# A change to a kernel

A Trainium2 kernel in raw Bass. Each change is traced through the code before it is run; then its result is given, and at the end why.

## The inputs

From the reference program:

~~~python
kernel_name = 'mk_vit_tower_d2_tok_img1024_r4_121459'
~~~

The reference program's inputs, by name, type and shape:

~~~text
x: float32 [16, 3, 96, 96]
L0_tok_W: float32 [256, 768]
L0_tok_b: float32 [256]
L0_tok_cls_token: float32 [1, 1, 256]
L0_tok_pos_enc: float32 [1, 37, 256]
L0_attn_w_up: float32 [1024, 256]
L0_attn_conv_w: float32 [512, 1, 4]
L0_attn_conv_b: float32 [512]
L0_attn_w_q: float32 [128, 4, 4]
L0_attn_w_k: float32 [128, 4, 4]
L0_attn_w_v: float32 [128, 4, 4]
L0_attn_w_ig: float32 [4, 1536]
L0_attn_b_ig: float32 [4]
L0_attn_w_fg: float32 [4, 1536]
L0_attn_b_fg: float32 [4]
L0_attn_ln_w: float32 [4, 128]
L0_attn_skip: float32 [512]
L0_attn_w_down: float32 [256, 512]
L0_ffn_router_w: float32 [256, 64]
L0_ffn_shared_gate_w: float32 [256, 128]
L0_ffn_shared_up_w: float32 [256, 128]
L0_ffn_shared_down_w: float32 [128, 256]
L0_ffn_expert_gate_k: float32 [64, 256, 128]
L0_ffn_expert_up_k: float32 [64, 256, 128]
L0_ffn_expert_down_k: float32 [64, 128, 256]
L1_attn_Wq: float32 [256, 256]
L1_attn_bq: float32 [256]
L1_attn_Wk: float32 [256, 256]
L1_attn_bk: float32 [256]
L1_attn_Wv: float32 [256, 256]
L1_attn_bv: float32 [256]
L1_attn_Wo: float32 [256, 256]
L1_ffn_w1: float32 [1024, 256]
L1_ffn_conv_w: float32 [1024, 1, 3]
L1_ffn_conv_b: float32 [1024]
L1_ffn_w2: float32 [256, 1024]
~~~

## The kernel

This version passes the check below. Parts that the changes do not touch are left out, as marked.

~~~python
from contextlib import ExitStack
import concourse.bass as bass
from concourse import mybir
F32 = mybir.dt.float32
F16 = mybir.dt.float16
BF16 = mybir.dt.bfloat16
ALU = mybir.AluOpType
ACT = mybir.ActivationFunctionType
AX = mybir.AxisListType.X
B, PATCHES, POS = 16, 36, 37
T = B * POS
HB = B // 2
HT = HB * POS
G, GT = B // 2, 2 * POS
D, DC = 256, 2
TOK_K = 6
INNER_C = 4
DH = 128
CONV = 4
E = 64
WE = 768
H1, HD1 = 16, 16
H1C = 8
SPILL = 64
PTW = 112
QH = 9
FC = 8
PARTS = ((0, 0), (0, 1), (1, 0))
MAGIC = 1.5 * 2.0 ** 23
NEG = -1.0e30
QK_SCALE = float(DH) ** -0.5
COLS = {}
# ... lines 33 to 38 left out
NCOLS = _n
def vit_tower(nc: bass.Bass, patches, tok_w, pos, cols, w_up, blocks, blocks_t, w_gates, w_down,
              w_router, w_shared, w_experts, l1_w, rope, ffn_w1, ffn_w2, out):
    with ExitStack() as ctx:
        def sb(name, shape, dt=F32):
            return ctx.enter_context(nc.sbuf_tensor(name, shape, dt))
        def sem(name):
            return ctx.enter_context(nc.semaphore(name))
        bank = [ctx.enter_context(nc.psum_tensor(f"bank{i}", [128, 512], F32)) for i in range(8)]
# ... lines 48 to 53 left out
        wdn = sb("wdn", [128, INNER_C, D])
# ... lines 55 to 61 left out
        ones = sb("ones", [128, 128])
# ... lines 63 to 67 left out
        restart_add = sb("restart_add", [INNER_C, B, POS])
        magic_col = sb("magic_col", [128, 1])
        eps_col = sb("eps_col", [128, 1])
        h = sb("h", [128, DC, T])
        xn = sb("xn", [128, DC, T])
        sq = sb("sq", [128, DC, T])
        rstd = sb("rstd", [128, T])
        root_warm = sb("root_warm", [128, 4])
        posb = sb("posb", [128, DC, POS])
        cls0 = sb("cls0", [128, DC])
        w1q = sb("w1q", [128, DC, 1024], BF16)
        w2q = sb("w2q", [128, FC, D], BF16)
        wabs = sb("wabs", [128, 2])
        wscale = sb("wscale", [128, 2])
        wmean = sb("wmean", [128, 2])
        arena = sb("arena", [128, 24064])
        where = [0]
        def take(n, start=None):
            if start is not None:
                where[0] = start
            a = where[0]
            where[0] += n
            assert where[0] <= 24064, where
            return arena[:, a:a + n]
        xm = take(INNER_C * T, 0).rearrange("p (c t) -> p c t", c=INNER_C)
        zs = take(INNER_C * T).rearrange("p (c t) -> p c t", c=INNER_C)
        xc = take(INNER_C * T).rearrange("p (c t) -> p c t", c=INNER_C)
        bd = take(12 * 128).rearrange("p (n m) -> p n m", n=12)
        bd_t = take(12 * 128).rearrange("p (n m) -> p n m", n=12)
        hst = take(INNER_C * T).rearrange("p (c t) -> p c t", c=INNER_C)
        q_hl = hst.rearrange("p c t -> p (c t)").bitcast(F16)
        k_hl = take(INNER_C * T + SPILL // 2).bitcast(F16)
        cacc = k_hl.bitcast(F32)[:, 0:INNER_C * T].rearrange("p (c t) -> p c t", c=INNER_C)
        v = take(G * 512).bitcast(F16).rearrange("p (w g m) -> p w g m", w=2, g=G)
        hraw = take(G * 512).rearrange("p (g m) -> p g m", g=G)
        lf = hraw.rearrange("p g m -> p (g m)")[0:INNER_C, 0:4 * T].rearrange("p (n t) -> p n t", n=4)
        patch_sb = arena[:, where[0] - G * 1024:where[0] - G * 1024 + TOK_K * B * PATCHES].rearrange(
            "p (k t) -> p k t", k=TOK_K)
        tokw = arena[:, where[0] - G * 1024 + TOK_K * B * PATCHES:
                     where[0] - G * 1024 + TOK_K * B * PATCHES + TOK_K * D].rearrange("p (k m) -> p k m", k=TOK_K)
        wraw1 = sb("wraw1", [128, DC, 1024])
        wraw2 = wup[:, :, :].rearrange("p a b -> p (a b)").rearrange("p (k m) -> p k m", k=FC)
# ... lines 110 to 143 left out
        gts = sb("gts", [64, T])
        arow = sb("arow", [INNER_C, T])
        rrow = sb("rrow", [INNER_C, 2, T])
        a3 = sb("a3", [96, T + SPILL], BF16)
        m3 = sb("m3", [96, T], BF16)
# ... lines 149 to 151 left out
        mrow = sb("mrow", [INNER_C, T])
        lcum = sb("lcum", [INNER_C, T])
# ... lines 154 to 160 left out
        stat = sb("stat", [GT, G * INNER_C, 6])
        mv = sb("mv", [GT, G * INNER_C, 2])
        tiny = sb("tiny", [GT, 6, G * INNER_C])
# ... lines 164 to 171 left out
        def col(name, i=0, rows=slice(0, 128)):
            a = COLS[name][0] + i
            return colp[rows, a:a + 1]
# ... lines 175 to 178 left out
        ld_bit = sem("ld_bit")
# ... lines 180 to 182 left out
        vec_step = sem("vec_step")
        act_step = sem("act_step")
        wscaled, wmean_done, wq_done = sem("wscaled"), sem("wmean_done"), sem("wq_done")
        wabs_done = sem("wabs_done")
        wmean_mm = sem("wmean_mm")
        bd_done = sem("bd_done")
        tok_mm = sem("tok_mm")
# ... lines 190 to 193 left out
        up_mm, xm_done, zs_done = sem("up_mm"), sem("xm_done"), sem("zs_done")
        conv_first, conv_done, xc_ready = sem("conv_first"), sem("conv_done"), sem("xc_ready")
        qk_mm, qkhi_done, qklo_done = sem("qk_mm"), sem("qkhi_done"), sem("qklo_done")
        gates_mm, gts_done = sem("gates_mm"), sem("gts_done")
        v_mm, v_done, vlo_done = sem("v_mm"), sem("v_done"), sem("vlo_done")
        absf_done, lnf_done, arow_done = sem("absf_done"), sem("lnf_done"), sem("arow_done")
        nrow_in, nrow_done, floor_mm = sem("nrow_in"), sem("nrow_done"), sem("floor_mm")
        s_mm, e_mm, d_done, c_done, c_split = sem("s_mm"), sem("e_mm"), sem("d_done"), sem("c_done"), sem("c_split")
        hv_mm, hraw_done, hstat_done = sem("hv_mm"), sem("hraw_done"), sem("hstat_done")
        hvar_done, hstd_done, hn_done = sem("hvar_done"), sem("hstd_done"), sem("hn_done")
        skip_done, ht_mm, hst_done, down0_mm = sem("skip_done"), sem("ht_mm"), sem("hst_done"), sem("down0_mm")
# ... lines 205 to 226 left out
        def half(x, c, hf):
            return x[:, c, hf * HT:(hf + 1) * HT]
        def images(ap):
            return ap.rearrange("p (b t) -> p b t", t=POS)
        LOOPS = E // 4 - 1
# ... lines 232 to 260 left out
        def _(pool):
            steps = [0]
            def link(ins):
                steps[0] += 1
                ins.then_inc(pool_step, 1)
                pool.wait_ge(pool_step, steps[0])
            def select(x, compare, fill, base, pattern, by, source=None):
                return pool.affine_select(out=x, in_=x if source is None else source, compare_op=compare, fill=fill,
                                          base=base, pattern=pattern, channel_multiplier=by)
# ... lines 270 to 295 left out
            link(pool.memset(restart_add[:, :, 0:1], NEG))
            pool.drain().then_inc(consts, 2)
            pool.wait_ge(ld_attn, 80)
            for dst, src in ((bd_t, blk_t), (bd, blk)):
                pool.tensor_tensor(dst.rearrange("p n (a b) -> p n a b", b=4),
                                   src[:, :, :].unsqueeze(2).broadcast_to([128, 12, 32, 4]),
                                   in_block[:, :].unsqueeze(1).unsqueeze(3).broadcast_to([128, 12, 32, 4]),
                                   ALU.mult).then_inc(bd_done, 1)
            for i, (raw, ints) in enumerate(((wraw1, w1q), (wraw2, w2q))):
                pool.wait_ge(wscaled, i + 1)
                link(pool.tensor_scalar(raw[:, :, :], raw[:, :, :], MAGIC, 1.0, ALU.subtract, ALU.min))
                pool.tensor_scalar(ints[:, :, :], raw[:, :, :], -1.0, None, ALU.max).then_inc(wq_done, 1)
            def split_low(w, slot, n):
                pool.wait_ge(whi_done, n + 1)
                pool.tensor_tensor(wlo[:, slot, :], w, whi[:, slot, :], ALU.subtract).then_inc(wlo_done, 1)
            split_low(shared_w[:, :], 3, 0)
            for e in range(3):
# ... lines 313 to 319 left out
        def _(pe):
            def layer_norm(n):
                for hf in range(2):
                    pe.wait_ge(h_ready, 4 * n + 2 * hf + 2)
                    for c in range(DC):
                        mm = pe.matmul(bank[4 + hf][:, 0:HT], mean_w[:, :], half(h, c, hf), start=c == 0, stop=c == DC - 1)
                    mm.then_inc(ln_mean, 1)
                for hf in range(2):
                    pe.wait_ge(ln_sq, 2 * n + hf + 1)
                    for c in range(DC):
                        mm = pe.matmul(bank[6 + hf][:, 0:HT], mean_w[:, :], half(sq, c, hf), start=c == 0, stop=c == DC - 1)
                    mm.then_inc(ln_var, 1)
# ... lines 332 to 344 left out
            for n in range(16):
# ... lines 346 to 348 left out
                if n >= 4:
                    pe.wait_ge((xm_done, zs_done)[n % 2], n // 2 - 1)
                for k in range(DC):
                    mm = pe.matmul(bank[n % 4][:, 0:HT], wup[:, k, m * 128:(m + 1) * 128], half(xn, k, hf),
# ... lines 353 to 363 left out
            pe.wait_ge(xm_done, 8)
            pe.wait_ge(zs_done, 8)
            for n in range(8):
                g = n
                b2 = 5 + n % 2
                if n >= 2:
                    pe.wait_ge(vlo_done, n - 1)
                for c in range(INNER_C):
                    mm = pe.matmul(bank[b2][0:GT, c * DH:(c + 1) * DH], xm[:, c, g * GT:(g + 1) * GT],
                                   bd[:, 8 + c, :], start=True, stop=True)
                mm.then_inc(v_mm, 1)
            for n in range(16):
                c, hf, kind = n // 4, (n // 2) % 2, n % 2
# ... lines 377 to 379 left out
                pe.matmul(bank[n % 4][:, 0:HT], bd[:, 4 * kind + c, :], half(xc, c, hf),
                          start=True, stop=True).then_inc(qk_mm, 1)
            pe.wait_ge(geff_done, 1)
            pe.wait_ge(vlo_done, 8)
            for hf in range(2):
                for c in range(INNER_C):
                    pe.matmul(bank[4 + hf][0:64, 0:HT], geff[:, c, :], half(xc, c, hf), start=c == 0, stop=False)
                for c in range(INNER_C):
                    mm = pe.matmul(bank[4 + hf][0:64, 0:HT], geff[:, 4 + c, :],
                                   half(xm, c, hf), start=False, stop=c == INNER_C - 1)
                mm.then_inc(gates_mm, 1)
            def scores(g):
                if g == 0:
                    pe.wait_ge(qklo_done, 16)
                if g >= 2:
                    pe.wait_ge(c_done, g - 1)
                tok = slice(g * GT, (g + 1) * GT)
                for c in range(INNER_C):
                    for i, (kw, qw) in enumerate(PARTS):
                        k_at = (kw * INNER_C + c) * T + g * GT
                        q_at = (qw * INNER_C + c) * T + g * GT
                        mm = pe.matmul(bank[g % 2][:, c * GT:(c + 1) * GT], k_hl[:, k_at:k_at + 128],
                                       q_hl[:, q_at:q_at + GT], start=i == 0, stop=i == 2)
                mm.then_inc(s_mm, 1)
                if g == 0:
                    pe.wait_ge(arow_done, 1)
                dst = bank[2 + g % 2]
                pe.matmul(dst[:, 0:INNER_C * GT], a3[0:68, g * GT:g * GT + 128], sel3[0:68, :, 0:GT], start=True, stop=False)
                for c in range(INNER_C):
                    pe.matmul(dst[:, c * GT:(c + 1) * GT], sel3[0:68, c, :], m3[0:68, tok], start=False, stop=False)
                pe.matmul(dst[:, 0:INNER_C * GT], ident_b[:, :], causal[:, :, :],
                          start=False, stop=True).then_inc(e_mm, 1)
            pe.wait_ge(consts, 2)
            scores(0)
            for g in range(G):
                if g + 1 < G:
                    scores(g + 1)
                if g == 0:
                    pe.wait_ge(nrow_done, 1)
                    for gg in range(G):
                        mm = pe.matmul(bank[7][0:GT, gg * INNER_C:(gg + 1) * INNER_C], nrow[:, gg * GT:(gg + 1) * GT],
                                       ident[0:INNER_C, 0:INNER_C], start=True, stop=True)
                    mm.then_inc(floor_mm, 1)
                    pe.wait_ge(gts_done, 2)
                pe.wait_ge(c_split, g + 1)
                if g >= 2:
                    pe.wait_ge(hstat_done, g - 1)
                    pe.wait_ge(hraw_done, g - 1)
                for c in range(INNER_C):
# ... lines 429 to 433 left out
                        mm = pe.matmul(bank[4 + g % 2][:, c * DH:(c + 1) * DH], (high, low)[cw],
                                       v[0:GT, vw, g, c * DH:(c + 1) * DH], start=i == 0, stop=i == 2)
                mm.then_inc(hv_mm, 1)
            pe.wait_ge(wabs_done, 2)
            pe.matmul(bank[3][:, 0:2], ones[:, :], wabs[:, :], start=True, stop=True).then_inc(wmean_mm, 1)
            for g in range(G):
                pe.wait_ge(hn_done, g + 1)
                if g >= 2:
                    pe.wait_ge(hst_done, g - 1)
                for c in range(INNER_C):
                    mm = pe.transpose(bank[g % 2][:, c * GT:(c + 1) * GT], hraw[0:GT, g, c * DH:(c + 1) * DH],
                                      ident[0:GT, 0:GT])
                mm.then_inc(ht_mm, 1)
            for hf in range(2):
                if hf == 0:
                    pe.wait_ge(hst_done, G)
                for m in range(DC):
                    for k in range(INNER_C):
                        mm = pe.matmul(bank[2 * hf + m][:, 0:HT], wdn[:, k, m * 128:(m + 1) * 128], half(hst, k, hf),
                                       start=k == 0, stop=k == INNER_C - 1)
                    mm.then_inc(down0_mm, 1)
            layer_norm(1)
            pe.wait_ge(ld_ffn, 32)
# ... lines 457 to 462 left out
            def into_hidden(dst, slot, at, hf, done):
                n = 0
                for k in range(DC):
                    w_at = slice(at + k * 128, at + (k + 1) * 128)
                    for w, x in ((whi, xhi), (whi, xlo), (wlo, xhi)):
                        mm = pe.matmul(dst[:, 0:HT], w[:, slot, w_at], half(x, k, hf), start=n == 0, stop=n == 5)
                        n += 1
                mm.then_inc(done, 1)
            def down(slot, hf, n, last=False):
                pe.wait_ge(alo_done, n + 1)
                s = hf
                for m in range(DC):
                    w_at = slice(512 + m * 128, 512 + (m + 1) * 128)
                    for i, (w, x) in enumerate(((whi, ahi), (whi, alo), (wlo, ahi))):
                        mm = pe.matmul(bank[2 * hf + m][:, 0:HT], w[:, slot, w_at], x[:, s, :],
                                       start=False, stop=last and i == 2, skip_group_check=True)
                mm.then_inc(down_mm, 1)
# ... lines 480 to 548 left out
            U = 3 * POS
# ... lines 550 to 565 left out
            def turn(b):
                pe.wait_ge(p_done, b // 2 + 1)
                if b >= 2:
                    pe.wait_ge(pt_done, b - 1)
                for u in range(6):
                    mm = pe.transpose(bank[2 + b % 2][0:2 * POS, 56 * u:56 * (u + 1)].bitcast(F16)[:, 0:U],
                                      ph[0:U, (b // 2) % 2, (b % 2) * 6 + u, :, :].rearrange("p w t -> p (w t)"),
                                      ident_h[0:U, 0:U])
                mm.then_inc(pt_mm, 1)
# ... lines 575 to 647 left out
        def _(a):
            def layer_norm(n):
                a.activation(root_warm[:, n:n + 1], eps_col[:, :], ACT.Sqrt)
                for hf in range(2):
                    a.wait_ge(ln_cent, 2 * n + hf + 1)
                    a.activation(sq[:, :, hf * HT:(hf + 1) * HT], xn[:, :, hf * HT:(hf + 1) * HT], ACT.Square).then_inc(ln_sq, 1)
                for hf in range(2):
                    a.wait_ge(ln_var, 2 * n + hf + 1)
                    a.activation(rstd[:, hf * HT:(hf + 1) * HT], bank[6 + hf][:, 0:HT], ACT.Sqrt,
                                 bias=eps_col[:, :]).then_inc(ln_std, 1)
            a.wait_ge(consts, 1)
            layer_norm(0)
            for n in range(8):
                a.wait_ge(up_mm, 2 * n + 2)
                hf, c = n // 4, n % 4
                a.activation(half(zs, c, hf), bank[(2 * n + 1) % 4][:, 0:HT], ACT.Silu).then_inc(zs_done, 1)
            for c in range(INNER_C):
                a.wait_ge(xm_done, 5 + c)
                a.activation(cacc[:, c, :], xm[:, c, :], ACT.Identity, bias=col("conv_b", c),
                             scale=col("conv_w", c * CONV + CONV - 1)).then_inc(conv_first, 1)
            for c in range(INNER_C):
                a.wait_ge(conv_done, c + 1)
                a.activation(xc[:, c, :], cacc[:, c, :], ACT.Silu).then_inc(xc_ready, 1)
            for g in range(G):
                a.wait_ge(v_mm, g + 1)
                if g == 0:
                    a.wait_ge(tok_mm, 4)
                a.activation(v[0:GT, 0, g, :], bank[5 + g % 2][0:GT, :], ACT.Copy).then_inc(v_done, 1)
            for n in range(16):
                c, hf, kind = n // 4, (n // 2) % 2, n % 2
                a.wait_ge(qk_mm, n + 1)
                at = c * T + hf * HT
                if kind:
                    a.activation(k_hl[:, at:at + HT], bank[n % 4][:, 0:HT], ACT.Copy).then_inc(qkhi_done, 1)
                else:
                    a.activation(q_hl[:, at:at + HT], bank[n % 4][:, 0:HT], ACT.Copy, scale=QK_SCALE).then_inc(qkhi_done, 1)
            a.wait_ge(absf_done, 1)
            a.activation(lf[:, 1, :], lf[:, 0, :], ACT.Exp, scale=-1.0).then_inc(act_step, 1)
            a.wait_ge(act_step, 1)
            a.activation(lf[:, 1, :], lf[:, 1, :], ACT.Ln, bias=ones[0:INNER_C, 0:1]).then_inc(lnf_done, 1)
            a.wait_ge(nrow_in, 1)
            a.activation(nrow[:, :], nrow[:, :], ACT.Exp, scale=-1.0).then_inc(nrow_done, 1)
            def decay(g):
                a.wait_ge(e_mm, g + 1)
                if g >= 2:
                    a.wait_ge(c_done, g - 1)
                a.activation(dmat[:, g % 2, :, :], bank[2 + g % 2][0:GT, 0:INNER_C * GT], ACT.Exp).then_inc(d_done, 1)
            decay(0)
            for g in range(G):
                if g + 1 < G:
                    decay(g + 1)
                a.wait_ge(hstat_done, g + 1)
                a.activation(hraw[0:GT, g, :], bank[4 + g % 2][0:GT, :], ACT.Copy).then_inc(hraw_done, 1)
            for c in range(INNER_C):
                a.activation(xc[:, c, :], xc[:, c, :], ACT.Copy, scale=col("skip", c)).then_inc(skip_done, 1)
            a.wait_ge(ld_bit, 64)
            for i, (raw, free) in enumerate(((wraw1, k_hl), (wraw2, q_hl))):
                a.activation(free[:, 0:2048], raw[:, :, :].rearrange("p a b -> p (a b)"), ACT.Abs,
                             accum_out=wabs[:, i:i + 1]).then_inc(wabs_done, 1)
            a.wait_ge(hvar_done, 1)
            a.activation(tiny[:, 3, :], tiny[:, 2, :], ACT.Sqrt, bias=eps_col[0:GT, :]).then_inc(hstd_done, 1)
            a.wait_ge(wmean_done, 1)
            for i, raw in enumerate((wraw1, wraw2)):
                a.activation(raw[:, :, :], raw[:, :, :], ACT.Identity, bias=magic_col[:, :],
                             scale=wscale[:, i:i + 1]).then_inc(wscaled, 1)
            layer_norm(1)
            a.wait_ge(ld_ffn, 32)
            a.activation(whi[:, 3, :], shared_w[:, :], ACT.Copy).then_inc(whi_done, 1)
            for hf in range(2):
                a.wait_ge(xn_ready, 2 + hf + 1)
                a.activation(xhi[:, :, hf * HT:(hf + 1) * HT], xn[:, :, hf * HT:(hf + 1) * HT], ACT.Copy).then_inc(xhi_done, 1)
            a.wait_ge(route_mm, 1)
            a.activation(aff[:, :, :].rearrange("p g e -> p (g e)"), bank[7][0:GT, :], ACT.Sigmoid).then_inc(aff_done, 1)
            def split_high(slot, reads):
                a.activation(whi[:, slot, :], stage[:, slot, :], ACT.Copy).then_inc(whi_done, 1)
            for e in range(3):
                if e % 2 == 0:
                    a.wait_ge(ld_stage[e // 2], 16)
                split_high(e, e)
            def silu(b, s, n):
                a.wait_ge(gate_mm, n + 1)
                a.activation(sg[:, s, :], b[:, 0:HT], ACT.Silu).then_inc(silu_done, 1)
# ... lines 730 to 766 left out
            U = 3 * POS
            def exps(n):
                a.wait_ge(sc_sub, n + 1)
                a.activation(pr[0:U, n % 2, :, :], pr[0:U, n % 2, :, :], ACT.Exp, scale=1.0 / 16.0).then_inc(sc_exp, 1)
            def outputs(b):
                a.wait_ge(pv_mm, b + 1)
                a.activation(otok[0:POS, b, :], bank[4 + b % 2][0:POS, 0:D], ACT.Copy).then_inc(ot_done, 1)
# ... lines 774 to 802 left out
        def _(d):
            steps = [0]
            def link(ins):
                steps[0] += 1
                ins.then_inc(vec_step, 1)
                d.wait_ge(vec_step, steps[0])
            def magnitude(out, x):
                return d.scalar_tensor_tensor(out=out, in0=x, scalar=-1.0, in1=x, op0=ALU.mult, op1=ALU.max)
            def layer_norm(n):
                for hf in range(2):
                    tok = slice(hf * HT, (hf + 1) * HT)
                    d.wait_ge(h_ready, 4 * n + 2 * hf + 2)
                    d.wait_ge(ln_mean, 2 * n + hf + 1)
                    d.tensor_tensor(xn[:, :, tok], h[:, :, tok],
                                    bank[4 + hf][:, 0:HT].unsqueeze(1).broadcast_to([128, DC, HT]), ALU.subtract).then_inc(ln_cent, 1)
                for hf in range(2):
                    tok = slice(hf * HT, (hf + 1) * HT)
                    d.wait_ge(ln_std, 2 * n + hf + 1)
                    link(d.reciprocal(rstd[:, tok], rstd[:, tok]))
                    d.tensor_tensor(xn[:, :, tok], xn[:, :, tok],
                                    rstd[:, tok].unsqueeze(1).broadcast_to([128, DC, HT]), ALU.mult).then_inc(xn_ready, 1)
            def add_to_h(banks, done, first):
                for hf in range(2):
                    for m in range(DC):
                        d.wait_ge(done, first + 2 * hf + m + 1)
                        d.tensor_tensor(half(h, m, hf), half(h, m, hf), banks[2 * hf + m][:, 0:HT], ALU.add).then_inc(h_ready, 1)
# ... lines 829 to 841 left out
            for n in range(8):
                hf, c = n // 4, n % 4
                d.wait_ge(up_mm, 2 * n + 1)
                d.tensor_copy(half(xm, c, hf), bank[(2 * n) % 4][:, 0:HT]).then_inc(xm_done, 1)
            d.wait_ge(geff_mm, 1)
            d.tensor_copy(geff[:, :, :].rearrange("p a b -> p (a b)"), bank[4][:, :]).then_inc(geff_done, 1)
# ... lines 848 to 854 left out
                    if back < CONV - 1:
                        link(ins)
                ins.then_inc(conv_done, 1)
            for n in range(G):
                d.wait_ge(v_done, n + 1)
                d.tensor_tensor(v[0:GT, 1, n, :], bank[5 + n % 2][0:GT, :], v[0:GT, 0, n, :], ALU.subtract).then_inc(vlo_done, 1)
            for n in range(16):
                c, hf, kind = n // 4, (n // 2) % 2, n % 2
                d.wait_ge(qkhi_done, n + 1)
                hi, lo = c * T + hf * HT, (INNER_C + c) * T + hf * HT
                if kind:
                    d.tensor_tensor(k_hl[:, lo:lo + HT], bank[n % 4][:, 0:HT], k_hl[:, hi:hi + HT], ALU.subtract).then_inc(qklo_done, 1)
                else:
                    d.scalar_tensor_tensor(out=q_hl[:, lo:lo + HT], in0=bank[n % 4][:, 0:HT], scalar=QK_SCALE,
                                           in1=q_hl[:, hi:hi + HT], op0=ALU.mult, op1=ALU.subtract).then_inc(qklo_done, 1)
            d.memset(k_hl[:, 2 * INNER_C * T:2 * INNER_C * T + SPILL], 0.0)
            for hf in range(2):
                d.wait_ge(gates_mm, hf + 1)
                d.tensor_scalar(gts[:, hf * HT:(hf + 1) * HT], bank[4 + hf][0:64, 0:HT], col("gate_b", 0, slice(0, 64)),
                                None, ALU.add).then_inc(gts_done, 1)
            d.wait_ge(gts_done, 2)
            d.tensor_scalar(lf[:, 2, :], gts[32:32 + INNER_C, :], 0.0, None, ALU.min)
            magnitude(lf[:, 0, :], gts[32:32 + INNER_C, :]).then_inc(absf_done, 1)
            d.wait_ge(lnf_done, 1)
            link(d.tensor_tensor(lf[:, 3, :], lf[:, 2, :], lf[:, 1, :], ALU.subtract))
            d.wait_ge(consts, 2)
            link(d.tensor_tensor_scan(lcum[:, :], restart_mul[:, :, :].rearrange("p b t -> p (b t)"), lf[:, 3, :], 0.0,
                                      ALU.mult, ALU.add))
            link(d.tensor_tensor(arow[:, :], gts[0:INNER_C, :], lcum[:, :], ALU.subtract))
            link(d.tensor_tensor_scan(mrow[:, :], restart_add[:, :, :].rearrange("p b t -> p (b t)"), arow[:, :], NEG,
                                      ALU.add, ALU.max))
            d.tensor_tensor(nrow[:, :], mrow[:, :], lcum[:, :], ALU.add).then_inc(nrow_in, 1)
            link(d.tensor_scalar(mrow[:, :], mrow[:, :], -1.0, None, ALU.mult))
            rows = ((arow, a3), (mrow, m3))
            for x, parts in rows:
                ins = d.tensor_copy(parts[0:INNER_C, 0:T], x[:, :])
            link(ins)
            for i, (x, parts) in enumerate(rows):
                ins = d.tensor_tensor(rrow[:, i, :], x[:, :], parts[0:INNER_C, 0:T], ALU.subtract)
            link(ins)
            for i, (x, parts) in enumerate(rows):
                ins = d.tensor_copy(parts[32:32 + INNER_C, 0:T], rrow[:, i, :])
            link(ins)
            for i, (x, parts) in enumerate(rows):
                link(d.tensor_copy(x[:, :], parts[32:32 + INNER_C, 0:T]))
                ins = d.tensor_tensor(parts[64:64 + INNER_C, 0:T], rrow[:, i, :], x[:, :], ALU.subtract)
            ins.then_inc(arow_done, 1)
            def weights(g):
                d.wait_ge(d_done, g + 1)
                d.wait_ge(s_mm, g + 1)
                d.tensor_tensor(cmat[:, g % 2, :], bank[g % 2][0:GT, 0:INNER_C * GT],
                                dmat[:, g % 2, :, :].rearrange("p c s -> p (c s)"), ALU.mult).then_inc(c_done, 1)
                d.wait_ge(c_done, g + 1)
                if g >= 2:
                    d.wait_ge(hv_mm, g - 1)
                high, low = (c_hl[:, g % 2, w, 0:INNER_C * GT] for w in range(2))
                link(d.tensor_copy(high, cmat[:, g % 2, :]))
                d.tensor_tensor(low, cmat[:, g % 2, :], high, ALU.subtract).then_inc(c_split, 1)
            weights(0)
            for g in range(G):
                if g + 1 < G:
                    weights(g + 1)
                d.wait_ge(hv_mm, g + 1)
                for c in range(INNER_C):
                    ins = d.bn_stats(stat[:, g * INNER_C + c, :], bank[4 + g % 2][0:GT, c * DH:(c + 1) * DH])
                ins.then_inc(hstat_done, 1)
            d.wait_ge(hstat_done, G)
            for n in range(G * INNER_C):
                ins = d.bn_aggr(mv[:, n, :], stat[:, n, :])
            d.wait_ge(floor_mm, 1)
            d.tensor_copy(floor_t[:, :], bank[7][0:GT, 0:G * INNER_C])
            link(d.tensor_copy(csum[:, :], bank[6][0:GT, 0:G * INNER_C]))
# ... lines 927 to 930 left out
            link(d.tensor_tensor(tiny[:, 1, :], tiny[:, 0, :], tiny[:, 0, :], ALU.mult))
            d.tensor_tensor(tiny[:, 2, :], tiny[:, 1, :], mv[:, :, 1], ALU.mult).then_inc(hvar_done, 1)
            d.wait_ge(hstd_done, 1)
            link(d.reciprocal(tiny[:, 4, :], tiny[:, 3, :]))
            link(d.tensor_tensor(tiny[:, 5, :], tiny[:, 4, :], tiny[:, 0, :], ALU.mult))
            d.wait_ge(hraw_done, G)
            for g in range(G):
                for c in range(INNER_C):
                    n = g * INNER_C + c
                    ins = d.tensor_scalar(hraw[0:GT, g, c * DH:(c + 1) * DH], hraw[0:GT, g, c * DH:(c + 1) * DH],
                                          mv[:, n, 0:1], tiny[:, 5, n:n + 1], ALU.subtract, ALU.mult)
                ins.then_inc(hn_done, 1)
            d.wait_ge(wmean_mm, 1)
            link(d.tensor_scalar(wmean[:, :], bank[3][:, 0:2], 1.0 / (D * 1024), 1e-5, ALU.mult, ALU.max))
            d.reciprocal(wscale[:, :], wmean[:, :]).then_inc(wmean_done, 1)
            d.wait_ge(skip_done, INNER_C)
            for g in range(G):
                d.wait_ge(ht_mm, g + 1)
                tok = slice(g * GT, (g + 1) * GT)
                for c in range(INNER_C):
                    ins = d.scalar_tensor_tensor(out=hst[:, c, tok], in0=bank[g % 2][:, c * GT:(c + 1) * GT],
                                                 scalar=col("ln_w", c), in1=xc[:, c, tok], op0=ALU.mult, op1=ALU.add)
                link(ins)
                d.tensor_tensor(hst[:, :, tok], hst[:, :, tok], zs[:, :, tok], ALU.mult).then_inc(hst_done, 1)
            add_to_h(bank[0:4], down0_mm, 0)
            layer_norm(1)
            for hf in range(2):
                tok = slice(hf * HT, (hf + 1) * HT)
                d.wait_ge(xhi_done, hf + 1)
                d.tensor_tensor(xlo[:, :, tok], xn[:, :, tok], xhi[:, :, tok], ALU.subtract).then_inc(xlo_done, 1)
            d.wait_ge(aff_done, 1)
            for g in range(G):
# ... lines 963 to 993 left out
            def four_experts(it):
                for j in range(4):
                    for hf in range(2):
                        r = 3 * (2 * j + hf)
                        hidden(bank[4 + (r + 1) % 4], bank[4 + (r + 2) % 4], hf, it * 8 + (2 * j + hf + 2))
# ... lines 999 to 1006 left out
            def low_part(n):
                hf, qk, m = n // 4, n // 2 % 2, n % 2
                hl = (q1_hl, k1_hl)[qk]
                d.wait_ge(rope_hi, n + 1)
                d.tensor_tensor(half(hl[:, 1], m, hf), rsum[:, n % 2, :], half(hl[:, 0], m, hf), ALU.subtract).then_inc(rope_done, 1)
# ... lines 1012 to 1041 left out
            U = 3 * POS
            def scores_of(n):
                return bank[n % 2][0:U, 0:12 * POS].rearrange("p (n t) -> p n t", t=POS)
            def subtract_max(n):
                d.wait_ge(sc_mm, n + 1)
                link(d.tensor_reduce(smx[0:U, n % 2, 0, :], scores_of(n), AX, ALU.max))
                d.tensor_tensor(pr[0:U, n % 2, :, :], scores_of(n),
                                smx[0:U, n % 2, 0, :].unsqueeze(2).broadcast_to([U, 12, POS]), ALU.subtract).then_inc(sc_sub, 1)
            def v1_low(n):
                d.wait_ge(v1hi_done, n + 1)
                d.tensor_tensor(v1[0:POS, 1, 2 * n:2 * n + 2, :], bank[4 + n % 2][0:POS, :].rearrange("p (b m) -> p b m", b=2),
                                v1[0:POS, 0, 2 * n:2 * n + 2, :], ALU.subtract).then_inc(v1lo_done, 1)
# ... lines 1054 to 1072 left out
            def token_scales(n):
                for i in range(2):
                    if i == 0:
                        d.wait_ge(amaxt_mm, n + 1)
                    ins = d.tensor_reduce(tmx[:, 4 * i:4 * i + 4], bank[4 + i][0:GT, :].rearrange("p (g f) -> p g f", g=4), AX, ALU.max)
                link(ins)
                link(d.tensor_scalar(tmx[:, :], tmx[:, :], 1e-5, None, ALU.max))
                link(d.reciprocal(tsc[:, 0, :], tmx[:, :]))
                d.tensor_scalar(tsc[:, 1, :], tmx[:, :], 1.0 / 127.0, None, ALU.mult)
                d.tensor_scalar(tsc[:, 0, :], tsc[:, 0, :], 127.0, None, ALU.mult).then_inc(tsc_done, 1)
                d.wait_ge(tsct_mm, n + 1)
                d.tensor_copy(tscT[:, :], bank[6][0:2 * G, 0:GT]).then_inc(tsct_done, 1)
            def inverse_scales(n):
                d.wait_ge(bc_mm, 2 * n + 2)
                for i in range(2):
                    ins = d.tensor_scalar(binv[:, i * HT:(i + 1) * HT], bank[6 + i][:, 0:HT], wmean[:, n:n + 1], None, ALU.mult)
                ins.then_inc(bc_done, 1)
            def quantize(dst, src, hf, done, by):
                n = src.shape[1]
                link(d.tensor_tensor(src, src, bank[4 + hf][:, 0:HT].unsqueeze(1).broadcast_to([128, n, HT]), ALU.mult))
                link(d.tensor_scalar(src, src, 127.0, -128.0, ALU.min, ALU.max))
                d.tensor_scalar(dst, src, MAGIC, MAGIC, ALU.add, ALU.subtract).then_inc(done, by)
# ... lines 1095 to 1142 left out
def _kmajor(w):
    k, m = w.shape
    return w.reshape(k // 128, 128, m).transpose(1, 0, 2)
def _columns(v):
    return v.reshape(-1, 128).T
def _rope_tables():
    import numpy as np
    freqs = np.float32(10000.0) ** (-np.arange(0, HD1, 2).astype(np.float32) / np.float32(HD1))
    ang = np.arange(POS, dtype=np.float32)[None, :] * freqs[:, None].astype(np.float32)
    f = (np.arange(128) % HD1) // 2
    sign = np.where(np.arange(128) % 2 == 0, -1.0, 1.0).astype(np.float32)[:, None]
    return np.stack([np.cos(ang)[f], np.sin(ang)[f] * sign], axis=1).astype(np.float32)
# ... lines 1155 to 1172 left out
    def expert(gate, up, down):
        n = gate.shape[0]
        rows = [w.reshape(n, 2, 128, 128).transpose(0, 2, 1, 3).reshape(n, 128, 256) for w in (gate, up)]
        return np.concatenate([*rows, down], axis=2)
# ... lines 1177 to 1187 left out
def kernel(**inputs):
    import numpy as np
    import concourse.bacc as bacc
    from concourse.bass_utils import run_bass_kernel_spmd
    nc = bacc.Bacc("TRN2", target_bir_lowering=False, num_devices=1)
    arrays = {k: np.ascontiguousarray(v) for k, v in _layouts({k: np.asarray(v) for k, v in inputs.items()}).items()}
    args = {k: nc.dram_tensor(k, v.shape, mybir.dt.from_np(v.dtype), kind="ExternalInput").ap() for k, v in arrays.items()}
    out = nc.dram_tensor("out", (128, DC, T), F32, kind="ExternalOutput").ap()
    vit_tower(nc, out=out, **args)
    r = run_bass_kernel_spmd(nc, [arrays], core_ids=[0])
    return r.results[0]["out"].transpose(2, 1, 0).reshape(B, POS, D)
~~~

## The check

Each version is built for the chip and then run in the instruction-level simulator with its race detector on. The run must end, and the outputs must be finite and agree with the reference within bounds. A version can fail by a data race, a semaphore race, a deadlock, NaN or inf, wrong values, a read of memory that it has not written, or a refusal by the build. The simulator fills memory that was never written with NaN and refuses most reads of bytes that still belong to an earlier tile.

## Change 1, to the kernel above

~~~diff
--- before.py
+++ after.py
@@ -72,7 +72,7 @@
         xn = sb("xn", [128, DC, T])
         sq = sb("sq", [128, DC, T])
         rstd = sb("rstd", [128, T])
-        root_warm = sb("root_warm", [128, 4])
+        root_warm = sb("root_warm", [128, 5])
         posb = sb("posb", [128, DC, POS])
         cls0 = sb("cls0", [128, DC])
         w1q = sb("w1q", [128, DC, 1024], BF16)
@@ -101,6 +101,7 @@
         v = take(G * 512).bitcast(F16).rearrange("p (w g m) -> p w g m", w=2, g=G)
         hraw = take(G * 512).rearrange("p (g m) -> p g m", g=G)
         lf = hraw.rearrange("p g m -> p (g m)")[0:INNER_C, 0:4 * T].rearrange("p (n t) -> p n t", n=4)
+        mid = lf[:, 0, :].bitcast(BF16).rearrange("p (n t) -> p n t", n=2)
         patch_sb = arena[:, where[0] - G * 1024:where[0] - G * 1024 + TOK_K * B * PATCHES].rearrange(
             "p (k t) -> p k t", k=TOK_K)
         tokw = arena[:, where[0] - G * 1024 + TOK_K * B * PATCHES:
@@ -197,6 +198,9 @@
         gates_mm, gts_done = sem("gates_mm"), sem("gts_done")
         v_mm, v_done, vlo_done = sem("v_mm"), sem("v_done"), sem("vlo_done")
         absf_done, lnf_done, arow_done = sem("absf_done"), sem("lnf_done"), sem("arow_done")
+        hcoef_done, hnv_done = sem("hcoef_done"), sem("hnv_done")
+        arow_in, mrow_in, gate_hi, gate_rest, gate_mid, mid_placed = (
+            sem("arow_in"), sem("mrow_in"), sem("gate_hi"), sem("gate_rest"), sem("gate_mid"), sem("mid_placed"))
         nrow_in, nrow_done, floor_mm = sem("nrow_in"), sem("nrow_done"), sem("floor_mm")
         s_mm, e_mm, d_done, c_done, c_split = sem("s_mm"), sem("e_mm"), sem("d_done"), sem("c_done"), sem("c_split")
         hv_mm, hraw_done, hstat_done = sem("hv_mm"), sem("hraw_done"), sem("hstat_done")
@@ -301,6 +305,13 @@
                                    src[:, :, :].unsqueeze(2).broadcast_to([128, 12, 32, 4]),
                                    in_block[:, :].unsqueeze(1).unsqueeze(3).broadcast_to([128, 12, 32, 4]),
                                    ALU.mult).then_inc(bd_done, 1)
+            pool.wait_ge(zs_done, 8)
+            pool.wait_ge(qk_mm, 16)
+            pool.wait_ge(gates_mm, 2)
+            for c in range(INNER_C):
+                link(pool.tensor_scalar(xc[:, c, :], xc[:, c, :], col("skip", c), None, ALU.mult))
+                link(pool.tensor_tensor(xc[:, c, :], xc[:, c, :], zs[:, c, :], ALU.mult))
+                pool.tensor_scalar(zs[:, c, :], zs[:, c, :], col("ln_w", c), None, ALU.mult).then_inc(skip_done, 1)
             for i, (raw, ints) in enumerate(((wraw1, w1q), (wraw2, w2q))):
                 pool.wait_ge(wscaled, i + 1)
                 link(pool.tensor_scalar(raw[:, :, :], raw[:, :, :], MAGIC, 1.0, ALU.subtract, ALU.min))
@@ -365,9 +376,9 @@
             pe.wait_ge(zs_done, 8)
             for n in range(8):
                 g = n
-                b2 = 5 + n % 2
-                if n >= 2:
-                    pe.wait_ge(vlo_done, n - 1)
+                b2 = 5 + n % 3
+                if n >= 3:
+                    pe.wait_ge(vlo_done, n - 2)
                 for c in range(INNER_C):
                     mm = pe.matmul(bank[b2][0:GT, c * DH:(c + 1) * DH], xm[:, c, g * GT:(g + 1) * GT],
                                    bd[:, 8 + c, :], start=True, stop=True)
@@ -402,7 +413,10 @@
                                        q_hl[:, q_at:q_at + GT], start=i == 0, stop=i == 2)
                 mm.then_inc(s_mm, 1)
                 if g == 0:
-                    pe.wait_ge(arow_done, 1)
+                    pe.wait_ge(wabs_done, 2)
+                    pe.matmul(bank[7][:, 64:66], ones[:, :], wabs[:, :], start=True, stop=True).then_inc(wmean_mm, 1)
+                    pe.wait_ge(arow_done, 2)
+                    pe.wait_ge(mid_placed, 2)
                 dst = bank[2 + g % 2]
                 pe.matmul(dst[:, 0:INNER_C * GT], a3[0:68, g * GT:g * GT + 128], sel3[0:68, :, 0:GT], start=True, stop=False)
                 for c in range(INNER_C):
@@ -416,6 +430,7 @@
                     scores(g + 1)
                 if g == 0:
                     pe.wait_ge(nrow_done, 1)
+                    pe.wait_ge(wmean_done, 1)
                     for gg in range(G):
                         mm = pe.matmul(bank[7][0:GT, gg * INNER_C:(gg + 1) * INNER_C], nrow[:, gg * GT:(gg + 1) * GT],
                                        ident[0:INNER_C, 0:INNER_C], start=True, stop=True)
@@ -434,10 +449,9 @@
                         mm = pe.matmul(bank[4 + g % 2][:, c * DH:(c + 1) * DH], (high, low)[cw],
                                        v[0:GT, vw, g, c * DH:(c + 1) * DH], start=i == 0, stop=i == 2)
                 mm.then_inc(hv_mm, 1)
-            pe.wait_ge(wabs_done, 2)
-            pe.matmul(bank[3][:, 0:2], ones[:, :], wabs[:, :], start=True, stop=True).then_inc(wmean_mm, 1)
             for g in range(G):
                 pe.wait_ge(hn_done, g + 1)
+                pe.wait_ge(hnv_done, g + 1)
                 if g >= 2:
                     pe.wait_ge(hst_done, g - 1)
                 for c in range(INNER_C):
@@ -445,11 +459,10 @@
                                       ident[0:GT, 0:GT])
                 mm.then_inc(ht_mm, 1)
             for hf in range(2):
-                if hf == 0:
-                    pe.wait_ge(hst_done, G)
+                pe.wait_ge(hst_done, G // 2 * (hf + 1))
                 for m in range(DC):
                     for k in range(INNER_C):
-                        mm = pe.matmul(bank[2 * hf + m][:, 0:HT], wdn[:, k, m * 128:(m + 1) * 128], half(hst, k, hf),
+                        mm = pe.matmul(bank[(2, 3, 6, 7)[2 * hf + m]][:, 0:HT], wdn[:, k, m * 128:(m + 1) * 128], half(hst, k, hf),
                                        start=k == 0, stop=k == INNER_C - 1)
                     mm.then_inc(down0_mm, 1)
             layer_norm(1)
@@ -665,14 +678,13 @@
                 a.wait_ge(xm_done, 5 + c)
                 a.activation(cacc[:, c, :], xm[:, c, :], ACT.Identity, bias=col("conv_b", c),
                              scale=col("conv_w", c * CONV + CONV - 1)).then_inc(conv_first, 1)
+            a.wait_ge(tok_mm, 4)
             for c in range(INNER_C):
+                for g in (2 * c, 2 * c + 1):
+                    a.wait_ge(v_mm, g + 1)
+                    a.activation(v[0:GT, 0, g, :], bank[5 + g % 3][0:GT, :], ACT.Copy).then_inc(v_done, 1)
                 a.wait_ge(conv_done, c + 1)
                 a.activation(xc[:, c, :], cacc[:, c, :], ACT.Silu).then_inc(xc_ready, 1)
-            for g in range(G):
-                a.wait_ge(v_mm, g + 1)
-                if g == 0:
-                    a.wait_ge(tok_mm, 4)
-                a.activation(v[0:GT, 0, g, :], bank[5 + g % 2][0:GT, :], ACT.Copy).then_inc(v_done, 1)
             for n in range(16):
                 c, hf, kind = n // 4, (n // 2) % 2, n % 2
                 a.wait_ge(qk_mm, n + 1)
@@ -685,6 +697,22 @@
             a.activation(lf[:, 1, :], lf[:, 0, :], ACT.Exp, scale=-1.0).then_inc(act_step, 1)
             a.wait_ge(act_step, 1)
             a.activation(lf[:, 1, :], lf[:, 1, :], ACT.Ln, bias=ones[0:INNER_C, 0:1]).then_inc(lnf_done, 1)
+            a.wait_ge(ld_bit, 64)
+            for i, (raw, free) in enumerate(((wraw1, sq), (wraw2, xn))):
+                a.activation(free[:, :, :].rearrange("p c t -> p (c t)").bitcast(F16)[:, 0:2048],
+                             raw[:, :, :].rearrange("p a b -> p (a b)"), ACT.Abs,
+                             accum_out=wabs[:, i:i + 1]).then_inc(wabs_done, 1)
+                if i == 0:
+                    a.wait_ge(arow_in, 1)
+                    a.activation(a3[0:INNER_C, 0:T], arow[:, :], ACT.Copy).then_inc(gate_hi, 1)
+            a.wait_ge(mrow_in, 1)
+            a.activation(m3[0:INNER_C, 0:T], mrow[:, :], ACT.Copy, scale=-1.0).then_inc(gate_hi, 1)
+            for i, parts in enumerate((a3, m3)):
+                a.wait_ge(gate_rest, i + 1)
+                a.activation(mid[:, i, :], rrow[:, i, :], ACT.Copy).then_inc(gate_mid, 1)
+            for i, parts in enumerate((a3, m3)):
+                a.wait_ge(gate_mid, i + 1)
+                a.activation(parts[32:32 + INNER_C, 0:T], mid[:, i, :], ACT.Copy).then_inc(mid_placed, 1)
             a.wait_ge(nrow_in, 1)
             a.activation(nrow[:, :], nrow[:, :], ACT.Exp, scale=-1.0).then_inc(nrow_done, 1)
             def decay(g):
@@ -698,18 +726,22 @@
                     decay(g + 1)
                 a.wait_ge(hstat_done, g + 1)
                 a.activation(hraw[0:GT, g, :], bank[4 + g % 2][0:GT, :], ACT.Copy).then_inc(hraw_done, 1)
-            for c in range(INNER_C):
-                a.activation(xc[:, c, :], xc[:, c, :], ACT.Copy, scale=col("skip", c)).then_inc(skip_done, 1)
-            a.wait_ge(ld_bit, 64)
-            for i, (raw, free) in enumerate(((wraw1, k_hl), (wraw2, q_hl))):
-                a.activation(free[:, 0:2048], raw[:, :, :].rearrange("p a b -> p (a b)"), ACT.Abs,
-                             accum_out=wabs[:, i:i + 1]).then_inc(wabs_done, 1)
+                if g in (1, 3):
+                    if g == 1:
+                        a.wait_ge(wmean_done, 1)
+                    i, raw = ((0, wraw1), (1, wraw2))[g // 2]
+                    a.activation(raw[:, :, :], raw[:, :, :], ACT.Identity, bias=magic_col[:, :],
+                                 scale=wscale[:, i:i + 1]).then_inc(wscaled, 1)
+            a.activation(root_warm[:, 4:5], eps_col[:, :], ACT.Sqrt)
             a.wait_ge(hvar_done, 1)
             a.activation(tiny[:, 3, :], tiny[:, 2, :], ACT.Sqrt, bias=eps_col[0:GT, :]).then_inc(hstd_done, 1)
-            a.wait_ge(wmean_done, 1)
-            for i, raw in enumerate((wraw1, wraw2)):
-                a.activation(raw[:, :, :], raw[:, :, :], ACT.Identity, bias=magic_col[:, :],
-                             scale=wscale[:, i:i + 1]).then_inc(wscaled, 1)
+            a.wait_ge(hcoef_done, 1)
+            for g in range(G):
+                for c in range(INNER_C - 1):
+                    n = g * INNER_C + c
+                    head = hraw[0:GT, g, c * DH:(c + 1) * DH]
+                    ins = a.activation(head, head, ACT.Identity, bias=tiny[:, 1, n:n + 1], scale=tiny[:, 5, n:n + 1])
+                ins.then_inc(hn_done, 1)
             layer_norm(1)
             a.wait_ge(ld_ffn, 32)
             a.activation(whi[:, 3, :], shared_w[:, :], ACT.Copy).then_inc(whi_done, 1)
@@ -855,9 +887,9 @@
                     if back < CONV - 1:
                         link(ins)
                 ins.then_inc(conv_done, 1)
-            for n in range(G):
-                d.wait_ge(v_done, n + 1)
-                d.tensor_tensor(v[0:GT, 1, n, :], bank[5 + n % 2][0:GT, :], v[0:GT, 0, n, :], ALU.subtract).then_inc(vlo_done, 1)
+                for n in (2 * c, 2 * c + 1):
+                    d.wait_ge(v_done, n + 1)
+                    d.tensor_tensor(v[0:GT, 1, n, :], bank[5 + n % 3][0:GT, :], v[0:GT, 0, n, :], ALU.subtract).then_inc(vlo_done, 1)
             for n in range(16):
                 c, hf, kind = n // 4, (n // 2) % 2, n % 2
                 d.wait_ge(qkhi_done, n + 1)
@@ -880,25 +912,24 @@
             d.wait_ge(consts, 2)
             link(d.tensor_tensor_scan(lcum[:, :], restart_mul[:, :, :].rearrange("p b t -> p (b t)"), lf[:, 3, :], 0.0,
                                       ALU.mult, ALU.add))
-            link(d.tensor_tensor(arow[:, :], gts[0:INNER_C, :], lcum[:, :], ALU.subtract))
-            link(d.tensor_tensor_scan(mrow[:, :], restart_add[:, :, :].rearrange("p b t -> p (b t)"), arow[:, :], NEG,
-                                      ALU.add, ALU.max))
+            d.tensor_tensor(arow[:, :], gts[0:INNER_C, :], lcum[:, :], ALU.subtract).then_inc(arow_in, 1)
+            d.wait_ge(arow_in, 1)
+            d.tensor_tensor_scan(mrow[:, :], restart_add[:, :, :].rearrange("p b t -> p (b t)"), arow[:, :], NEG,
+                                 ALU.add, ALU.max).then_inc(mrow_in, 1)
+            d.wait_ge(gate_hi, 1)
+            d.tensor_tensor(rrow[:, 0, :], arow[:, :], a3[0:INNER_C, 0:T], ALU.subtract).then_inc(gate_rest, 1)
+            d.wait_ge(mrow_in, 1)
+            d.wait_ge(gate_hi, 2)
+            d.scalar_tensor_tensor(out=rrow[:, 1, :], in0=mrow[:, :], scalar=-1.0, in1=m3[0:INNER_C, 0:T],
+                                   op0=ALU.mult, op1=ALU.subtract).then_inc(gate_rest, 1)
             d.tensor_tensor(nrow[:, :], mrow[:, :], lcum[:, :], ALU.add).then_inc(nrow_in, 1)
-            link(d.tensor_scalar(mrow[:, :], mrow[:, :], -1.0, None, ALU.mult))
-            rows = ((arow, a3), (mrow, m3))
-            for x, parts in rows:
-                ins = d.tensor_copy(parts[0:INNER_C, 0:T], x[:, :])
-            link(ins)
-            for i, (x, parts) in enumerate(rows):
-                ins = d.tensor_tensor(rrow[:, i, :], x[:, :], parts[0:INNER_C, 0:T], ALU.subtract)
-            link(ins)
-            for i, (x, parts) in enumerate(rows):
-                ins = d.tensor_copy(parts[32:32 + INNER_C, 0:T], rrow[:, i, :])
-            link(ins)
-            for i, (x, parts) in enumerate(rows):
-                link(d.tensor_copy(x[:, :], parts[32:32 + INNER_C, 0:T]))
-                ins = d.tensor_tensor(parts[64:64 + INNER_C, 0:T], rrow[:, i, :], x[:, :], ALU.subtract)
-            ins.then_inc(arow_done, 1)
+            for i, parts in enumerate((a3, m3)):
+                d.wait_ge(gate_rest, i + 1)
+                d.wait_ge(gate_mid, i + 1)
+                d.tensor_tensor(parts[64:64 + INNER_C, 0:T], rrow[:, i, :], mid[:, i, :], ALU.subtract).then_inc(arow_done, 1)
+            d.wait_ge(wmean_mm, 1)
+            link(d.tensor_scalar(wmean[:, :], bank[7][:, 64:66], 1.0 / (D * 1024), 1e-5, ALU.mult, ALU.max))
+            d.reciprocal(wscale[:, :], wmean[:, :]).then_inc(wmean_done, 1)
             def weights(g):
                 d.wait_ge(d_done, g + 1)
                 d.wait_ge(s_mm, g + 1)
@@ -910,6 +941,11 @@
                 high, low = (c_hl[:, g % 2, w, 0:INNER_C * GT] for w in range(2))
                 link(d.tensor_copy(high, cmat[:, g % 2, :]))
                 d.tensor_tensor(low, cmat[:, g % 2, :], high, ALU.subtract).then_inc(c_split, 1)
+            def aggregate(g):
+                d.wait_ge(hstat_done, g + 1)
+                for n in range(g * INNER_C, (g + 1) * INNER_C):
+                    ins = d.bn_aggr(mv[:, n, :], stat[:, n, :])
+                return ins
             weights(0)
             for g in range(G):
                 if g + 1 < G:
@@ -918,9 +954,9 @@
                 for c in range(INNER_C):
                     ins = d.bn_stats(stat[:, g * INNER_C + c, :], bank[4 + g % 2][0:GT, c * DH:(c + 1) * DH])
                 ins.then_inc(hstat_done, 1)
-            d.wait_ge(hstat_done, G)
-            for n in range(G * INNER_C):
-                ins = d.bn_aggr(mv[:, n, :], stat[:, n, :])
+                if g >= 1:
+                    aggregate(g - 1)
+            ins = aggregate(G - 1)
             d.wait_ge(floor_mm, 1)
             d.tensor_copy(floor_t[:, :], bank[7][0:GT, 0:G * INNER_C])
             link(d.tensor_copy(csum[:, :], bank[6][0:GT, 0:G * INNER_C]))
@@ -933,26 +969,22 @@
             d.wait_ge(hstd_done, 1)
             link(d.reciprocal(tiny[:, 4, :], tiny[:, 3, :]))
             link(d.tensor_tensor(tiny[:, 5, :], tiny[:, 4, :], tiny[:, 0, :], ALU.mult))
+            d.scalar_tensor_tensor(out=tiny[:, 1, :], in0=mv[:, :, 0], scalar=-1.0, in1=tiny[:, 5, :],
+                                   op0=ALU.mult, op1=ALU.mult).then_inc(hcoef_done, 1)
             d.wait_ge(hraw_done, G)
+            c = INNER_C - 1
             for g in range(G):
-                for c in range(INNER_C):
-                    n = g * INNER_C + c
-                    ins = d.tensor_scalar(hraw[0:GT, g, c * DH:(c + 1) * DH], hraw[0:GT, g, c * DH:(c + 1) * DH],
-                                          mv[:, n, 0:1], tiny[:, 5, n:n + 1], ALU.subtract, ALU.mult)
-                ins.then_inc(hn_done, 1)
-            d.wait_ge(wmean_mm, 1)
-            link(d.tensor_scalar(wmean[:, :], bank[3][:, 0:2], 1.0 / (D * 1024), 1e-5, ALU.mult, ALU.max))
-            d.reciprocal(wscale[:, :], wmean[:, :]).then_inc(wmean_done, 1)
+                n = g * INNER_C + c
+                d.tensor_scalar(hraw[0:GT, g, c * DH:(c + 1) * DH], hraw[0:GT, g, c * DH:(c + 1) * DH],
+                                mv[:, n, 0:1], tiny[:, 5, n:n + 1], ALU.subtract, ALU.mult).then_inc(hnv_done, 1)
             d.wait_ge(skip_done, INNER_C)
             for g in range(G):
                 d.wait_ge(ht_mm, g + 1)
                 tok = slice(g * GT, (g + 1) * GT)
-                for c in range(INNER_C):
-                    ins = d.scalar_tensor_tensor(out=hst[:, c, tok], in0=bank[g % 2][:, c * GT:(c + 1) * GT],
-                                                 scalar=col("ln_w", c), in1=xc[:, c, tok], op0=ALU.mult, op1=ALU.add)
-                link(ins)
-                d.tensor_tensor(hst[:, :, tok], hst[:, :, tok], zs[:, :, tok], ALU.mult).then_inc(hst_done, 1)
-            add_to_h(bank[0:4], down0_mm, 0)
+                link(d.tensor_tensor(hst[:, :, tok], bank[g % 2][:, 0:INNER_C * GT].rearrange("p (c t) -> p c t", c=INNER_C),
+                                     zs[:, :, tok], ALU.mult))
+                d.tensor_tensor(hst[:, :, tok], hst[:, :, tok], xc[:, :, tok], ALU.add).then_inc(hst_done, 1)
+            add_to_h(bank[2:4] + bank[6:8], down0_mm, 0)
             layer_norm(1)
             for hf in range(2):
                 tok = slice(hf * HT, (hf + 1) * HT)
~~~

### Trace

1. The hunks, in order.
- `root_warm` grows to 5 columns. `mid` is added as a bf16 view of `lf[:, 0, :]`.
- Eight semaphores are added: `hcoef_done`, `hnv_done`, `arow_in`, `mrow_in`, `gate_hi`, `gate_rest`, `gate_mid`, `mid_placed`.
- Pool takes over the skip scaling and rewrites `xc` and `zs`.
- The PE V product rotates over banks 5, 6, 7, and the weight-mean product moves to `bank[7][:, 64:66]`. `arow_done` now counts to 2. Transposes also wait on `hnv_done`, and down0 uses banks 2, 3, 6, 7.
- ACT interleaves V copies with conv, runs Abs early into `sq`/`xn`, makes the bf16 splits, scales raw weights inside the g loop, and normalises three heads of four.
- DVE interleaves V lows with conv, shortens the gate chain, aggregates per group, normalises head 3, and combines `hst` in two operations over four heads.

2. Does the V rotation block? PE n=0,1,2 write banks 5,6,7 freely, and n=3 waits `vlo_done` 1. ACT c=0 needs `v_mm` 2, gives `v_done` 2, then waits `conv_done` 1. DVE conv c=0 needs only the earlier `conv_first`, then gives `vlo_done` 1 and 2. For c=1, `v_mm` 4 needs `vlo_done` 1, which is met. For c=3, `v_mm` 8 (n=7) waits `vlo_done` 5, produced in DVE c=2 after `v_done` 5, which ACT gives before `conv_done` 3. There is no cycle. For reuse, n=3 rewrites bank 5 after the low part of n=0, which itself followed ACT's copy. Bank 7's earlier reader, layer norm's Sqrt, precedes `zs_done` 8 on ACT, and PE waits for that.

3. Could ACT overwrite `v` over live patches? `a.wait_ge(tok_mm, 4)` now stands before the loop, so it is kept. `cacc` shares bytes with `k_hl`: the DVE low writes follow `qkhi_done`, raised by ACT instructions behind all four Silus. The Trainium skill states that ScalarE is strict FIFO.

4. Pool waits `zs_done` 8, `qk_mm` 16 and `gates_mm` 2. The readers of `xc` are the QK products and the gates, all covered. For each c, the scale by `skip` is linked, the product with `zs` is linked, then `zs` is scaled by `ln_w`. The read of old `zs` thus ends before its rewrite. `colp` was read by ACT for conv before `xc_ready`, and `qk_mm` follows that. All operands are fp32 SBUF, legal for Pool. Before these waits Pool raises `bd_done` and `consts`, so PE can reach the gates. `skip_done` reaches 4, as DVE expects.
Algebra: (x·ln_w + xc·skip)·zs equals x·(zs·ln_w) + xc·skip·zs, so the new `hst` agrees.

5. Early Abs writes 2048 fp16 elements, that is 1024 of 1184 fp32 words, in `sq` and `xn`. Is `xn` still read? The up products are its readers, and ACT's n=7 Silu waited `up_mm` 16. `sq` is read by the variance products, and ACT waited `ln_var` 2. Later, DVE rewrites `xn` in layer norm 1 after `wmean_mm`, which follows `wabs_done` 2. The loads behind `ld_bit` are in left-out lines, so their issue condition cannot be checked. The wait of 64 is kept.

6. Gate chain. DVE raises `arow_in` and waits for it, then raises `mrow_in`. ACT does Abs 1, copies `a3` high (`gate_hi` 1), does Abs 2, waits `mrow_in`, and copies -`mrow` to `m3` (`gate_hi` 2). DVE raises `gate_rest` 1 after `gate_hi` 1, then 2. ACT raises `gate_mid` 1 and 2, then waits them and raises `mid_placed` 2. DVE waits both `gate_rest` and `gate_mid` before each low part. Each wait has an earlier producer. Signs: `rrow[1]` = -mrow - high, and `nrow` uses the unnegated `mrow`, as required.

7. `mid` covers 2·592 bf16 in the 592 fp32 words of `lf` row 0. Its old reader, the Exp, completed under `act_step`. Rows 1 to 3 are apart. `hraw[0]` overwrites these bytes only after `hv_mm`, which follows `e_mm`, which follows `arow_done` 2 and `mid_placed` 2. The initial clearing of `a3`/`m3` is left out. If it is Pool work, `consts` 2 was awaited by DVE before `arow_in`, and the ACT writes come after that.

8. Weight mean. PE in scores(0) waits `wabs_done` 2, whose producer needs `arow_in` but no PE result later than the gates. Bank 7 is free because `vlo_done` 8 was awaited. DVE reads columns 64:66 after `wmean_mm` and raises `wmean_done`. PE writes columns 0:32 of the same bank only after `pe.wait_ge(wmean_done, 1)`, so there is no bank conflict. DVE reaches that read before weights(0) and needs no `e_mm`, so no deadlock results.

9. ACT scales `wraw1` at g=1 and `wraw2` at g=3 (1//2=0, 3//2=1), after `wmean_done`. The Abs reads are behind `wabs_done` 2, which PE awaited. Pool waits `wscaled` per matrix.

10. Does ACT's Identity on `hraw` read its own uncompleted Copy? ACT does not wait `hraw_done`. The chain is Copy g=7, Sqrt with `hstd_done`, DVE wait, `hcoef_done`, ACT wait. By FIFO, the Sqrt's completion comes after the Copy's, so the read is ordered. DVE head 3 waits `hraw_done` 8, and its columns are disjoint from ACT's. `tiny[:, 5]` is linked before `tiny[:, 1]` is rewritten, and the old `tiny[:, 1]` reader finished under `hvar_done`. The bias is -mean·scale, which matches subtract then multiply.

11. aggregate(g-1) waits `hstat_done` g, already raised by DVE, and no `bn_aggr` is lost: groups 0..6 in the loop, 7 after it. Later links cover `mv` before its use.

12. down0: half 0 needs groups 0..3, 4·74=296=HT, with `hst_done` 4. Half 1 needs 8. Banks 2 and 3 were last read by decay, which precedes `c_split` 8. Banks 6 and 7 were read by the `csum` and `floor_t` copies, before any `hst_done`. `add_to_h` takes 2,3,6,7 in the same order. Layer norm 1 writes banks 6 and 7 after PE has waited `h_ready` 8, hence after the adds. The expert `down` uses `start=False` on banks 0..3, and its opener is left out. Both versions leave stale data in banks 2 and 3, while banks 0 and 1 now hold transposes. An opener that works over stale sums would work here, but that line is unseen.

13. Space grows by 4 bytes per partition. The full semaphore count cannot be formed against the 256 on the core, of which some are reserved.

14. No fault is found in the printed lines. The riskiest new access is ACT's in-place normalisation of `hraw`, closed by `a.wait_ge(hcoef_done, 1)` through `hstd_done`. Next is the shared bank 7, closed by `pe.wait_ge(wmean_done, 1)`. The forecast is a pass, with residual doubt in the left-out load and expert lines.

Verdict before the run: it passes the check (chance of passing: 80 in 100).

### Result

The version passed the check.

## Why change 1 passed

A near version failed with a data race:

~~~text
PsumBankConflict: PSUM bank conflict (core 0): PE WRITE(bank7) and the earlier DVE READ(bank7) both use PSUM bank 7, partitions 0-31, and nothing orders them: the earlier instruction is DVE instruction #76 and engine PE is only synchronized with DVE instructions through #75.
Prior Instruction I-3311 : DVE TensorScalarPtr wait:S[wmean_mm]>=1 out=[dt.float32@wmean_set:[[2, 128], [1, 2]]] in=[dt.float32@bank7_set+64:[[512, 128], [1, 2]], 0.000003814697265625, 0.00001] op0=AluOpType.mult reverse0=False op1=AluOpType.max reverse1=False apply_transpose=False is_tensor_scalar_addr=False is_scalar_tensor_tensor=False is_tensor_tensor_scan=False negate_second_output=False  update:S[vec_step]++1
[cut]
~~~

From that version to this one:

~~~diff
--- before.py
+++ after.py
@@ -431,4 +431,5 @@
                 if g == 0:
                     pe.wait_ge(nrow_done, 1)
+                    pe.wait_ge(wmean_done, 1)
                     for gg in range(G):
                         mm = pe.matmul(bank[7][0:GT, gg * INNER_C:(gg + 1) * INNER_C], nrow[:, gg * GT:(gg + 1) * GT],
@@ -462,5 +463,5 @@
                 for m in range(DC):
                     for k in range(INNER_C):
-                        mm = pe.matmul(bank[2 * hf + m][:, 0:HT], wdn[:, k, m * 128:(m + 1) * 128], half(hst, k, hf),
+                        mm = pe.matmul(bank[(2, 3, 6, 7)[2 * hf + m]][:, 0:HT], wdn[:, k, m * 128:(m + 1) * 128], half(hst, k, hf),
                                        start=k == 0, stop=k == INNER_C - 1)
                     mm.then_inc(down0_mm, 1)
@@ -984,5 +985,5 @@
                                      zs[:, :, tok], ALU.mult))
                 d.tensor_tensor(hst[:, :, tok], hst[:, :, tok], xc[:, :, tok], ALU.add).then_inc(hst_done, 1)
-            add_to_h(bank[0:4], down0_mm, 0)
+            add_to_h(bank[2:4] + bank[6:8], down0_mm, 0)
             layer_norm(1)
             for hf in range(2):
~~~

The easiest place to break was bank 7. `pe.matmul(bank[7][:, 64:66], ...)` puts the weight means there, DVE reads them, and PE then writes `bank[7][0:GT, gg * INNER_C:(gg + 1) * INNER_C]`. Disjoint columns give no protection: the message counts "both use PSUM bank 7, partitions 0-31", and the Trainium skill's PSUM page also guards by bank and quadrant.

The older wait, `pe.wait_ge(nrow_done, 1)`, reaches back only to `nrow_in`, which DVE raises before it reads `bank[7][:, 64:66]`. The near version's furthest wait on DVE was `pe.wait_ge(arow_done, 2)`, raised by the last DVE instruction before that read. Its message names that DVE read as #76, with PE synchronized only through #75. The added `pe.wait_ge(wmean_done, 1)` closes the pair: the read is linked, and the later `d.reciprocal(wscale...)` raises `wmean_done`. DVE reaches both before `weights(0)`, so no cycle forms.

The repair's other differing lines likely close a second conflict, which the message does not name. With `bank[2 * hf + m]`, half 0 could write banks 0 and 1 while DVE still reads `bank[g % 2]` for groups 6 and 7: its own wait is `hst_done` 4, and the transposes of group 7 have waited only for `hst_done` 6. Banks 2, 3, 6 and 7, matched by `add_to_h(bank[2:4] + bank[6:8], ...)`, avoid that. A chip run is not run.

The trace in hindsight. The forecast was right. Step 8 decided it, naming the exact wait whose absence raised the near version's message. Step 7 is false in "`hraw[0]` overwrites these bytes": row 0 of `lf` has 592 words and `hraw[0]` has 512, so the last 80 lie in `hraw[1]`. That group is written later still, so the order holds. Step 12 cleared the new banks but did not say why banks 0 and 1 could not serve half 0. Step 10 takes completion order from FIFO, which is an inference from the skill's queue rule. Steps 5, 7, 12 and 13 touched left-out loads, clearing, opener and semaphore count; the pass settles them for the simulator alone.

To carry over. When a small result is moved into a PSUM bank that another product soon writes, check that the writer waits for a semaphore raised after the small result's read, even if the columns differ. When a consumer starts on half of the groups, check that its output banks are not still being read for the other half.
